# A change to a kernel

A Trainium2 kernel in raw Bass. Each change is traced through the code before it is run; then its result is given, and at the end why.

## The inputs

The reference program's inputs, by name, type and shape:

~~~text
x: float32 [8, 512, 256]
ctx_1024: float32 [8, 512, 256]
L0_xattn_Wq: float32 [256, 256]
L0_xattn_bq: float32 [256]
L0_xattn_Wk: float32 [256, 256]
L0_xattn_bk: float32 [256]
L0_xattn_Wv: float32 [256, 256]
L0_xattn_bv: float32 [256]
L0_xattn_Wo: float32 [256, 256]
L0_xattn_bo: float32 [256]
L0_ffn_W1: float32 [8, 1024, 256]
L0_ffn_b1: float32 [8, 1024]
L0_ffn_W2: float32 [8, 256, 1024]
L0_ffn_b2: float32 [8, 256]
~~~

## The kernel

This version passes the check below. Parts that the changes do not touch are left out, as marked.

~~~python
from contextlib import ExitStack
import concourse.bass as bass
from concourse import mybir
F32 = mybir.dt.float32
F32R = mybir.dt.float32r
ALU = mybir.AluOpType
ACT = mybir.ActivationFunctionType
AX = mybir.AxisListType
P = 128
B = 8
S = 512
D = 256
H = 16
HD = D // H
INTER = 1024
C = S // P
F = D // P
# ... lines 18 to 25 stand in the diff
HALF = 64
KN, KS = HALF - 1, HALF
PAIRS = H // 2
LAST = B - 1
B2_STEPS = 11
WQ, WK, WV, WO = range(4)
SPLITS = ((0, 0), (1, 0), (0, 1))
# ... lines 33 to 43 stand in the diff
QK_BANKS, WO_BANKS, V_BANKS = CHAIN_BANKS[:4], CHAIN_BANKS[4:6], CHAIN_BANKS[6:]
YT_BANKS = (1, 2)
# ... lines 46 to 56 stand in the diff
EVEN_AT = (19, 49)
MASK_AT = (29, 60)
HI_AT = (8, 13, 17, 20)
LO_AT = (9, 15, 19, 21)
W21_HI_AT = (2, 4)
B2_AT = 3
W21_LO_AT = (3, 4)
ATTN_AT = (51, 15)
# ... lines 65 to 81 stand in the diff
LAST_SUMS_BANK, LAST_INV_BANK = 3, 7
LAST_YT_BANKS = (4, 5)
LAST_Z_BANKS = (0, 1, 3, 7)
LAST_WARM_BANK = 3
def xattn_ffn(nc, x, xT, ctxT, wqT, bq, wkT, bk, wvT, bv, woT, bo, w1, b1, w2T, b2, out):
    with ExitStack() as stack:
        def sb(name, shape, dt=F32):
            return stack.enter_context(nc.sbuf_tensor(name, shape, dt))
        def pb(name):
            return stack.enter_context(nc.psum_tensor(name, [P, S], F32))
        def sem(name):
            return stack.enter_context(nc.semaphore(name))
        ident = sb("ident", [P, P])
        ones = sb("ones", [P, P])
        pick = sb("pick", [P, 4, 2])
# ... lines 97 to 105 left out
        x_in = sb("x_in", [P, C, D])
        ctx_hi = sb("ctx_hi", [P, F, S], F32R)
        ctx_lo = sb("ctx_lo", [P, F, S], F32R)
# ... lines 109 to 115 stand in the diff
        normedT_lo = sb("normedT_lo", [P, F, S], F32R)
        stats = [sb(f"stats{i}", [P, C, 6]) for i in range(2)]
        mean_var = [sb(f"mean_var{i}", [P, C, 2]) for i in range(2)]
        var_eps = [sb(f"var_eps{i}", [P, C]) for i in range(2)]
        norm_in = [sb(f"norm_in{i}", [P, 2, C]) for i in range(2)]
        rstd = [norm_in[i][:, 0, :] for i in range(2)]
        shift = [norm_in[i][:, 1, :] for i in range(2)]
        hi = sb("hi", [P, 2, 2, S], F32R)
        lo = sb("lo", [P, 2, 2, S], F32R)
        qs = sb("qs", [P, PAIRS, S], F32R)
        ks = sb("ks", [P, PAIRS, S], F32R)
        v_nat = sb("v_nat", [P, C, D])
# ... lines 128 to 134 stand in the diff
        odd_sum = sb("odd_sum", [P, S])
        sums = sb("sums", [P, 32])
        inv_small = sb("inv_small", [P, 32])
        inv_sum = sb("inv_sum", [P, S])
        attnT_hi = sb("attnT_hi", [P, 2, S], F32R)
        attnT_lo = sb("attnT_lo", [P, 2, S], F32R)
# ... lines 141 to 146 left out
        b2_all = [sb(f"b2_all{i}", [P, D]) for i in range(2)]
        w21_hi = [sb(f"w21_hi{i}", [P, F, D], F32R) for i in range(2)]
# ... lines 149 to 154 stand in the diff
        pv_bank = pb("pv")
        misc = [pb("misc0"), pb("misc1"), pb("misc2")]
        misc += st_bank + nat_bank + [pv_bank]
# ... lines 158 to 163 stand in the diff
        stacked = [sem(f"stacked{g}") for g in range(QUADS)]
        max_rows = sem("max_rows")
# ... lines 166 to 172 left out
        dve_set = sem("dve_set")
# ... lines 174 to 176 left out
        pv_done = sem("pv_done")
        maxT_done = sem("maxT_done")
        xT_done = sem("xT_done")
# ... lines 180 to 183 left out
        xn_ready = sem("xn_ready")
# ... lines 185 to 187 left out
        qk_first = sem("qk_first")
        qk_done = sem("qk_done")
        v_done = sem("v_done")
# ... lines 191 to 198 left out
        yT_done = sem("yT_done")
        z_done = sem("z_done")
        w21_done = sem("w21_done")
        exp_done = sem("exp_done")
        xT_ready = sem("xT_ready")
        yT_ready = sem("yT_ready")
        hi_ready = sem("hi_ready")
        yT_hi = sem("yT_hi")
        ctx_hi_ready = sem("ctx_hi_ready")
# ... lines 208 to 214 left out
        b2_ready = sem("b2_ready")
        w21_ready = sem("w21_ready")
        max_done = sem("max_done")
        lo_ready = sem("lo_ready")
        max_ready = sem("max_ready")
        v_ready = sem("v_ready")
# ... lines 221 to 225 left out
        aggr_done = [sem("xaggr_done"), sem("yaggr_done")]
        root_step = [sem("xroot_step"), sem("yroot_step")]
        rstd_ready = [sem("xrstd_ready"), sem("yrstd_ready")]
        norm_ready = [sem("xnorm_ready"), sem("ynorm_ready")]
        v_stacked = sem("v_stacked")
        attn_ready = sem("attn_ready")
        ctx_ready = sem("ctx_ready")
# ... lines 233 to 249 left out
                  ((nc.sync, "sp"), (nc.vector, "dve"), (nc.gpsimd, "pool"), (nc.tensor, "pe"))}
# ... lines 251 to 254 left out
        def st_of(u, prep):
            return (st_bank + nat_bank)[u % 4] if not prep and u >= LAST_ST else st_bank[u % 2]
# ... lines 257 to 265 left out
        def wait(eng, s, value):
            if not (isinstance(value, int) and value <= 0):
                eng.wait_ge(s, value)
        def wait_apart(eng, s, value):
            wait(eng, s, value)
            if not isinstance(value, int):
                eng.sem_inc(passed[eng.engine], 1)
# ... lines 273 to 282 left out
        def _(sp):
            def load_x(b):
                wait_apart(sp, stat_done[0], 4 * b)
                sp.dma_start(x_in[:, :, :], x[b].rearrange("(p c) d -> p c d", c=C)).then_inc(x_loaded, 16)
# ... lines 287 to 289 left out
            def save_ln(b):
                wait_apart(sp, rstd_ready[0], b + 1)
                wait_apart(sp, ln_ready, 16 * (b - 1))
                sp.dma_start(ln_dram.rearrange("t (p c) -> p t c", c=C), norm_in[0][:, :, :]).then_inc(ln_saved, 16)
# ... lines 294 to 299 stand in the diff
                sp.dma_start(ctx_in[:, :, :], ctxT[b].rearrange("f p s -> p f s")).then_inc(ctx_loaded, 16)
            def load_y(b):
                wait_apart(sp, stored, 32 * b)
                sp.dma_start(y[:, :, :], x[b].rearrange("(c p) d -> p c d", p=P)).then_inc(y_loaded, 16)
            def load_ffn(b, half):
                if half == 0:
                    wait_apart(sp, w21_done, b)
                    wait_apart(sp, b2_part_ready, b)
                part = slice(4 * half, 4 * half + 4)
                sp.dma_start(w1_in[:, part, :],
                             w1[b].rearrange("(p o) d -> p o d", o=OC)[:, part, :]).then_inc(ffn_loaded, 16)
                sp.dma_start(w2_in[:, part, :],
                             w2T[b].rearrange("(p o) d -> p o d", o=OC)[:, part, :]).then_inc(ffn_loaded, 16)
            def load_bias(b):
                sp.dma_start(b1_in[:, :], b1[b].rearrange("(p o) -> p o", o=OC)).then_inc(ffn_loaded, 16)
                sp.dma_start(b2_in[:, :], b2[b].rearrange("(a d) -> a d", a=1)).then_inc(ffn_loaded, 16)
            def stack_keys(b, g, order=QK_ORDER):
                wait_apart(sp, st_done, UNITS * (b - 1) + 16 * g + 16)
                wait_apart(sp, lo_ready, 4 * b + order.index((1, g // 2)) + 1)
                spread_heads(ks, 1, g)
            def stack_queries(b, g, order=QK_ORDER):
                wait_apart(sp, st_done, UNITS * (b - 1) + 16 * g + 16)
                wait_apart(sp, lo_ready, 4 * b + order.index((0, g // 2)) + 1)
                spread_heads(qs, 0, g)
            def spread_slot(dst, which, g, slot):
                rows = slice(64 * (g % 2), 64 * (g % 2) + 64)
                src = (hi, lo)[SLOTS[slot][which]]
                sp.dma_start(dst[slot:P:4, 2 * g:2 * g + 2, :].bitcast(F32),
                             src[rows, which, g // 2, :].bitcast(F32)).then_inc(stacked[g], 16)
# ... lines 329 to 331 left out
            def store_max(b, g):
                wait_apart(sp, max_ready, 4 * b + g + 1)
                wait_apart(sp, st_done, UNITS * (b - 1) + 16 * g + 16)
                dst = qs[KN:P:HALF, 2 * g:2 * g + 2, :].bitcast(F32)
                sp.dma_start(dst.rearrange("a h (c t) -> a (h c) t", c=C),
                             max_hi[:, :].bitcast(F32)).then_inc(max_rows, 16)
# ... lines 338 to 362 left out
            def turn(b, odd, post, prep, load):
# ... lines 364 to 374 left out
                if load:
                    load_xT(b + 2)
                if prep:
                    stack_keys(b + 1, 0)
# ... lines 379 to 389 stand in the diff
                    stack_keys(b + 1, 1)
                    stack_queries(b + 1, 1)
                gather_sums(b, 0)
                if load:
                    load_ctx(b + 2)
# ... lines 395 to 400 stand in the diff
                if post:
                    store_out(b - 1, 0)
                    store_out(b - 1, 1)
                if prep:
                    store_max(b + 1, 0)
# ... lines 406 to 408 left out
            sp.dma_start(x_in[:, :, :], x[0].rearrange("(c p) d -> p c d", p=P)).then_inc(x_loaded, 16)
            load_ctx(0)
            load_w(WK, wkT, const_k)
            sp.dma_start(bqk[:, 1, :], bk).then_inc(const_k, 16)
            load_w(WQ, wqT, const_q)
            sp.dma_start(bq_in[:, :], bq).then_inc(const_q, 16)
            load_w(WV, wvT, const_in)
# ... lines 416 to 446 stand in the diff
            sp.wait_ge(stored, 32 * B)
        @block.tensor
        def _(pe):
            mm = nc.tensor.matmul
            def rows(t):
                return slice(HALF * t, HALF * t + HALF)
            def stay_warm(n, bank):
                for _ in range(n):
                    mm(misc[bank][:, 0:P], ones[:, :], ident[:, :], start=True, stop=True)
# ... lines 456 to 463 left out
            def st(b, u, prep):
# ... lines 465 to 469 left out
                wait(pe, exp_done, UNITS * b + u - (3 if not prep and u >= LAST_ST + 2 else 1))
                mm(st_of(u, prep)[:, :], ks[rows(jp), 2 * g + jj, kc * P:(kc + 1) * P], qs[rows(jp), 2 * g + jj, :],
                   start=True, stop=True).then_inc(st_done, 1)
            def pv(b, n):
                g, kc = n // 4, n % 4
# ... lines 475 to 479 left out
                    else:
                        wait(pe, odd_copied, pair)
# ... lines 482 to 488 stand in the diff
                for n, (i, j) in enumerate(SPLITS):
                    last = mm(dst, left[i], right[j], start=start and n == 0, stop=stop and n == 2)
                return last
            def halves(pair, *index):
                return [t[index] for t in pair]
            ALL = slice(None)
            def transposeT(bank, f):
                for c in range(C):
                    last = nc.tensor.transpose(misc[bank][:, c * P:(c + 1) * P],
# ... lines 498 to 504 stand in the diff
                                   halves(src, ALL, f, ALL), start=(f == 0), stop=(f == F - 1))
                last.then_inc(qk_first, 1)
            def first_v(c, bank):
                for f in range(F):
                    last = product(misc[bank][:, (c % 2) * D:(c % 2 + 1) * D],
                                   halves((ctx_hi, ctx_lo), ALL, f, slice(c * P, (c + 1) * P)),
                                   halves((w_hi, w_lo), ALL, WV, f, ALL), start=(f == 0), stop=(f == F - 1))
                return last
# ... lines 513 to 550 left out
            def link_begin(b, k, post, prep):
                if prep:
                    if k == 0:
                        wait(pe, ctx_ready, b + 2)
# ... lines 555 to 562 stand in the diff
                        wait(pe, lo_ready, 4 * (b + 1) + k - 2)
                    if k == 6:
                        wait(pe, lo_ready, 4 * (b + 1) + 4)
                        wait(pe, max_ready, 4 * b + 3)
                if post:
                    if k == 4:
                        wait(pe, attn_ready, 2 * b - 1)
                        wait(pe, w21_ready, b + 1)
                        if prep:
                            wait(pe, b2_ready, b + 1)
                    if k == 5:
# ... lines 574 to 579 stand in the diff
                    wait(pe, qk_half, 4 * b + i + 1)
# ... lines 581 to 596 left out
            def z_step(b, odd, n):
# ... lines 598 to 600 left out
                for k in range(3):
                    for t in range(2):
                        half = t ^ phase
# ... lines 604 to 623 left out
            def w21_step(b, n, with_b2):
# ... lines 625 to 638 left out
            def w21_begin(b, post):
                wait(pe, ffn_loaded, 96 * (b + 2))
                wait(pe, max_ready, 4 * b + 4)
                wait(pe, lo_ready, 4 * (b + 1) + 3)
# ... lines 643 to 648 stand in the diff
                        w21_step(b, n, prep)
# ... lines 650 to 662 stand in the diff
                            if prep:
                                wait(pe, lo_ready, 4 * (b + 1) + 4)
                            wait_apart(pe, max_done, UNITS * b + 48)
                        maxT_half(b, 2, t)
                for n, at in enumerate(YT_UNITS):
                    if post and at == u:
                        if n == 0:
                            wait(pe, y_ready, 2 * b)
                            wait(pe, max_ready, 4 * b + 3)
                            if prep:
                                wait(pe, v_ready, 2 * (b + 1) + 1)
                            wait_apart(pe, norm_ready[1], 4 * b)
# ... lines 675 to 695 left out
                for t, at in enumerate(MAXT_UNITS[0]):
                    if prep and at == u:
                        if t == 0:
                            wait(pe, v_ready, 2 * (b + 1) + 1)
# ... lines 700 to 703 left out
            def turn(b, odd, post, prep, load):
                for u in range(UNITS):
# ... lines 706 to 708 left out
                    for n, at in enumerate(PV_UNITS):
                        if post and at == UNITS + u:
                            pv(b - 1, n)
                    for n, at in enumerate(PV_UNITS):
# ... lines 713 to 751 stand in the diff
            for n, at in enumerate(PV_UNITS):
                if at >= UNITS:
                    pv(LAST, n)
            pe.wait_ge(last_comb, 1)
            pe.wait_ge(exp_done, UNITS * B)
# ... lines 757 to 760 left out
            pe.wait_ge(attn_ready, 2 * LAST + 1)
            pe.wait_ge(max_done, UNITS * B)
            pe.wait_ge(out_ready, 2 * LAST)
# ... lines 764 to 783 left out
            for f in range(F):
                transposeT(LAST_YT_BANKS[f], f).then_inc(yT_done, 1)
            stay_warm(6, 6)
            for c in range(C):
                for f in range(F):
                    if c == 0:
                        pe.wait_ge(yT_ready, 2 * LAST + f + 1)
# ... lines 791 to 793 left out
        def _(act):
            def exp(b, u, prep):
# ... lines 796 to 803 stand in the diff
            def yT_copy(b, f):
                wait(act, yT_done, b + 1)
# ... lines 806 to 812 stand in the diff
            def hi_half(b, i):
                which, m = QK_ORDER[i]
# ... lines 815 to 817 left out
                act.activation(hi[:, which, m, :], misc[QK_BANKS[i]][:, :], ACT.Identity,
                               bias=bqk[:, which, m:m + 1]).then_inc(hi_ready, 1)
            def even_quad(b, pair):
                n = 2 * b + pair
                wait(act, pv_done, 16 * b + 8 * pair + 4)
                wait(act, sums_in, 32 * n)
                act.activation(even_sum[:, :], pv_bank[:, :], ACT.Copy).then_inc(even_out, 1)
            def mask_even(b, pair):
# ... lines 826 to 828 left out
                act.activation(even_ctx[:, :], even_sum[:, :], ACT.Copy,
                               scale=half_lo[:, 0:1]).then_inc(even_masked, 1)
# ... lines 831 to 836 left out
            def normalise(which, src, c0, c1):
                for c in range(c0, c1):
                    act.activation(normed[:, c, :], src[:, c, :], ACT.Identity, bias=shift[which][:, c:c + 1],
                                   scale=rstd[which][:, c:c + 1]).then_inc(norm_ready[which], 1)
            def b2_copy(b, odd):
                wait(act, w21_done, b + 1)
                wait(act, yb_ready, b - 1)
                act.activation(b2_all[odd][:, :], misc[W21_BANKS[0]][:, D:2 * D], ACT.Copy).then_inc(b2_ready, 1)
            def w21_copy(b, odd, f):
                wait(act, w21_done, b + 1)
                wait(act, z_done, b - 1)
                act.activation(w21_hi[odd][:, f, :], misc[W21_BANKS[f]][:, 0:D], ACT.Copy).then_inc(w21_hi_ready, 1)
            def ctx_split(b):
# ... lines 850 to 859 stand in the diff
                wait(act, divided, n + 1)
                wait(act, wo_done, 2 * b)
                act.activation(attnT_hi[:, pair, :], pair_ctx[:, :], ACT.Copy).then_inc(attn_hi_ready, 1)
            def turn(b, odd, post, prep, load):
                for u in range(UNITS):
# ... lines 865 to 876 stand in the diff
                        if prep and at == u:
                            hi_half(b + 1, i)
                    for pair, at in enumerate(EVEN_AT):
# ... lines 880 to 884 left out
                    if not prep and u == 57:
                        wait(act, sums_in, 32 * (2 * b + 1))
                        wait(act, odd_out, 2 * b + 1)
                        act.activation(odd_sum[:, :], even_sum[:, :], ACT.Copy,
                                       scale=half_hi[:, 0:1]).then_inc(last_even, 1)
                    if u == ODD_AT[0]:
                        odd_quad(b, 0)
                    for c, at in enumerate(NORM_AT):
# ... lines 893 to 903 stand in the diff
                        x_split(b + 2)
                    if load and u == CTX_SPLIT_AT:
# ... lines 906 to 935 stand in the diff
            act.wait_ge(rstd_ready[1], B)
            normalise(1, y, 3, C)
            act.wait_ge(z_done, LAST)
            for f in range(F):
                act.wait_ge(yT_done, LAST + f + 1)
                act.activation(normedT_hi[:, f, :], misc[LAST_YT_BANKS[f]][:, :], ACT.Copy).then_inc(yT_hi, 1)
        @block.vector
        def _(dve):
# ... lines 944 to 956 left out
            def statistics(which, src, c0, c1):
                for c in range(c0, c1):
                    dve.bn_stats(stats[which][:, c, :], src[:, c, :]).then_inc(stat_done[which], 1)
            def aggregate(which, b):
                wait(dve, stat_done[which], 4 * b + 4)
                wait_apart(dve, rstd_ready[which], b)
                for c in range(C):
                    dve.bn_aggr(mean_var[which][:, c, :], stats[which][:, c, :]).then_inc(aggr_done[which], 1)
            def lo_part(b, i, order, bank):
                which, m = order[i]
                wait(dve, hi_ready, 4 * b + i + 1)
                dve.scalar_tensor_tensor(lo[:, which, m, :], misc[bank][:, :], bqk[:, which, m:m + 1],
                                         hi[:, which, m, :].bitcast(F32), ALU.add,
                                         ALU.subtract).then_inc(lo_ready, 1)
            def rest(dst, src, hi_part, done):
                dve.tensor_tensor(dst, src, hi_part.bitcast(F32), ALU.subtract).then_inc(done, 1)
# ... lines 973 to 979 left out
            def w21_rest(b, odd, f, with_b2):
# ... lines 981 to 988 left out
            def w_rest(w):
                wait(dve, w_hi_ready, (WK, WQ, WV, WO).index(w) + 1)
                dve.scalar_tensor_tensor(w_lo[:, w], w_in[:, w], SCALE if w == WQ else 1.0,
                                         w_hi[:, w].bitcast(F32), ALU.mult, ALU.subtract).then_inc(w_ready, 1)
            def v_copy(b, half, bank):
                wait(dve, v_done, 2 * b + half + 1)
                wait(dve, v_stacked, 4 * b)
                dve.tensor_tensor(v_nat[:, 2 * half:2 * half + 2, :],
                                  misc[bank][:, :].rearrange("p (c d) -> p c d", c=2), bv_all[:, :, :].to_broadcast([P, 2, D]),
                                  ALU.add).then_inc(v_ready, 1)
# ... lines 999 to 1025 left out
            def turn(b, odd, post, prep, load):
                for u in range(UNITS):
                    for row, n in nats_of(b, u, post, prep):
                        row_max(row, n)
                    for c, at in enumerate(STATS_AT):
                        if load and at == u:
                            if c == 0:
                                wait(dve, x_loaded, 16 * (b + 3))
                                wait(dve, aggr_done[0], 4 * (b + 2))
                            statistics(0, x_in, c, c + 1)
                    if load and u == AGGR_AT[0]:
                        aggregate(0, b + 2)
                    if post:
                        if u == JOIN_AT[1]:
                            join(b - 1, 1)
# ... lines 1041 to 1048 stand in the diff
                        if prep and at == u:
                            lo_part(b + 1, i, QK_ORDER, QK_BANKS[i])
                    if u == MAX_AT[2]:
                        max_halves(b, 2)
                    for half, at in enumerate(Y_AT):
# ... lines 1054 to 1069 left out
                    for half, at in enumerate(OUT_AT):
                        if post and at == u:
# ... lines 1072 to 1080 stand in the diff
            dve.tensor_reduce(half_hi[:, :], halves[:, 1], AX.XY, ALU.add).then_inc(dve_set, 1)
# ... lines 1082 to 1113 stand in the diff
            dve.scalar_tensor_tensor(odd_sum[:, :], pv_bank[:, :], half_lo[:, 0:1], odd_sum[:, :],
                                     ALU.mult, ALU.add).then_inc(last_comb, 1)
            dve.wait_ge(even_masked, 2 * B)
            dve.wait_ge(attn_ready, 2 * LAST + 1)
            dve.scalar_tensor_tensor(pair_ctx[:, :], pv_bank[:, :], half_hi[:, 0:1], even_ctx[:, :],
                                     ALU.mult, ALU.add).then_inc(odd_out, 1)
            dve.wait_ge(last_sums, 1)
            dve.wait_ge(inv_saved, 32 * (2 * LAST + 1))
            dve.reciprocal(inv_small[:, :], misc[LAST_SUMS_BANK][:, 0:32]).then_inc(recip_ready, 1)
            dve.wait_ge(recip_ready, 2 * B)
            dve.tensor_copy(even_sum[:, :].rearrange("p (k i) -> p k i", i=HD),
                            inv_small[:, :].unsqueeze(2).to_broadcast([P, 32, HD])).then_inc(last_recip, 1)
            dve.wait_ge(last_inv, 1)
            dve.wait_ge(odd_out, 2 * B)
            dve.wait_ge(wo_done, 2 * LAST)
            dve.tensor_tensor(pair_ctx[:, :], pair_ctx[:, :], misc[LAST_INV_BANK][:, :],
                              ALU.mult).then_inc(divided, 1)
# ... lines 1131 to 1133 left out
            dve.wait_ge(aggr_done[1], 4 * LAST)
# ... lines 1135 to 1138 left out
                dve.wait_ge(last_y, c + 1)
                dve.bn_stats(stats[1][:, c, :], y[:, c, :]).then_inc(stat_done[1], 1)
# ... lines 1141 to 1146 stand in the diff
            for f in range(F):
                yT_rest(LAST, f, LAST_YT_BANKS[f])
            for c in range(C):
# ... lines 1150 to 1154 left out
        def _(pool):
            def inverse_root(which, b):
                wait(pool, aggr_done[which], 4 * b + 4)
                if which:
                    wait_apart(pool, norm_ready[1], 4 * b)
# ... lines 1160 to 1173 left out
            def v_stack(b, g):
                wait(pool, v_ready, 2 * b + 2)
                wait_apart(pool, pv_done, 16 * (b - 1) + 4 * g + 4)
                at = 16 * (g % 2)
                pool.tensor_copy(vs[:, :, 4 * g:4 * g + 4, at:at + 16],
                                 v_nat[:, :, 64 * g:64 * g + 64].rearrange("p c (h d) -> p c h d", h=4))\
                    .then_inc(v_stacked, 1)
# ... lines 1181 to 1190 left out
            def ctx_rest(b):
                wait(pool, ctx_hi_ready, b + 1)
                pool.tensor_tensor(ctx_lo[:, :, :], ctx_in[:, :, :], ctx_hi[:, :, :].bitcast(F32),
                                   ALU.subtract).then_inc(ctx_ready, 1)
            def x_norm(b):
                wait(pool, xT_loaded, 16 * b)
                wait(pool, ln_ready, 16 * b)
                pool.tensor_tensor(xT_in[:, :, :], xT_in[:, :, :], ln_bc[:, 0:1, :].to_broadcast([P, F, S]),
                                   ALU.mult).then_inc(xn_step, 1)
                wait(pool, xn_step, b)
                pool.tensor_tensor(xT_in[:, :, :], xT_in[:, :, :], ln_bc[:, 1:2, :].to_broadcast([P, F, S]),
                                   ALU.add).then_inc(xn_ready, 1)
            def x_rest(b):
                wait(pool, xT_hi_ready, b)
                pool.tensor_tensor(xT_lo[:, :, :], xT_in[:, :, :], xT_hi[:, :, :].bitcast(F32),
                                   ALU.subtract).then_inc(xT_ready, 1)
# ... lines 1207 to 1217 left out
            def b2_parts(b):
# ... lines 1219 to 1237 left out
            def turn(b, odd, post, prep, load):
                if post:
                    v_stack(b, 3)
                    divide(b - 1, 1)
# ... lines 1242 to 1251 stand in the diff
                    v_stack(b + 1, 0)
                    v_stack(b + 1, 1)
# ... lines 1254 to 1263 stand in the diff
            pool.wait_ge(pool_set, 1)
            pool.affine_select(out=ident[:, :], in_=ident[:, :], compare_op=ALU.not_equal, fill=1.0, base=0,
                               pattern=[[-1, P]], channel_multiplier=1).then_inc(pool_set, 1)
            pool.wait_ge(pool_set, 3)
            pool.memset(qs[:, :, :].bitcast(F32), 0.0).then_inc(rows_set, 1)
# ... lines 1269 to 1283 stand in the diff
def kernel(**inputs):
    import numpy as np
# ... lines 1286 to 1317 left out
~~~

## The check

Each version is built for the chip and then run in the instruction-level simulator with its race detector on. The run must end, and the outputs must be finite and agree with the reference within bounds. A version can fail by a data race, a semaphore race, a deadlock, NaN or inf, wrong values, a read of memory that it has not written, or a refusal by the build. The simulator fills memory that was never written with NaN and refuses most reads of bytes that still belong to an earlier tile.

## Change 1, to the kernel above

~~~diff
--- before.py
+++ after.py
@@ -18,8 +18,9 @@
 OC = INTER // P
 QUADS = H // 4
 UNITS = QUADS * 16
-LEAD = 28
-FIRST_LEAD = 26
+LEAD = 24
+FIRST_LEAD = 21
+PROBS = 4
 EPS = 1e-5
 SCALE = float(HD) ** -0.5
 SLOTS = ((0, 0), (1, 0), (0, 1))
@@ -33,11 +34,10 @@
 ST_HEADS = ((0, 0), (0, 1), (1, 0), (1, 1))
 NAT_HEADS = ((0, 1), (0, 0), (1, 1), (1, 0))
 STACKS = 2 * len(SLOTS) * 16
-FIRST_ORDER = ((1, 0), (1, 1), (0, 0), (0, 1))
 QK_ORDER = ((1, 0), (0, 0), (1, 1), (0, 1))
-FIRST_BANKS = (0, 1, 5, 6)
+FIRST_BANKS = (0, 1, 3, 4)
 FIRST_XT_BANKS = (3, 4)
-FIRST_V_BANKS = (2, 7)
+FIRST_V_BANKS = (0, 7)
 CHAIN = (("qk", 0), ("qk", 1), ("qk", 2), ("qk", 3), ("wo", 0), ("wo", 1), ("v", 0), ("v", 1))
 LINKS = len(CHAIN)
 CHAIN_BANKS = (2, 0, 1, 2, 0, 1, 2, 0)
@@ -46,11 +46,11 @@
 Z_BANKS = (1, 2)
 W21_BANKS = (0, 1)
 MAXT_BANKS = (2, 1, 2, 0)
-CHAIN_UNITS = ((2, 2, 3, 3, 4, 4), (5, 6, 7, 7, 7, 8), (10, 10, 11, 11, 11, 12), (14, 15, 15, 15, 15, 15), (18, 19, 19, 19, 19, 20), (21, 22, 22, 23, 24, 24), (27, 27, 27, 27, 28, 28), (29, 30, 30, 31, 31, 31), (34, 34, 35, 35, 36, 36))
+CHAIN_UNITS = ((2, 2, 3, 3, 4, 4), (5, 6, 7, 7, 7, 8), (12, 12, 12, 13, 13, 13), (14, 15, 15, 15, 15, 15), (18, 19, 19, 19, 19, 20), (21, 22, 22, 23, 24, 24), (27, 27, 27, 27, 28, 28), (29, 30, 30, 31, 31, 31), (34, 34, 35, 35, 36, 36))
 YT_UNITS = (36, 36, 36, 36, 38, 38, 39, 39)
 Z_UNITS = (43, 43, 43, 43, 47, 47, 47, 48)
 W21_UNITS = (51, 51, 52, 52, 52, 53, 55, 55, 59, 59, 60, 63, 63, 63, 63, 66)
-MAXT_UNITS = ((54, 55), (6, 7), (23, 24), (39, 40))
+MAXT_UNITS = ((57, 58), (9, 10), (25, 26), (41, 42))
 PV_UNITS = tuple(4 * n + 5 for n in range(16))
 ODD_AT = (35, 1)
 JOIN_AT = (37, 2)
@@ -65,17 +65,23 @@
 NORM_AT = (33, 33, 34, 34)
 YT_HI_AT = (39, 40)
 YT_LO_AT = (40, 41)
-X_SPLIT_AT = 47
-FIRST_X_SPLIT_AT = 1
+X_SPLIT_AT = 60
+FIRST_X_SPLIT_AT = 3
 CTX_SPLIT_AT = 45
 STATS_AT = (13, 13, 14, 14)
 AGGR_AT = (15, 29)
 INVERT_AT = (43, 7)
-MAX_AT = (57, 9, 24, 43)
+MAX_AT = (59, 10, 26, 43)
 Y_AT = (25, 28)
 V_AT = (33, 36)
 OUT_AT = (49, 53)
-FIRST_W21_AT = (3, 4, 5, 6, 7, 8, 9, 10, 11, 12, 13, 14, 15, 16, 19, 20)
+FIRST_W21_UNITS = (20, 20, 21, 21, 21, 22, 22, 23, 23, 23, 24, 24, 25, 25, 26, 26)
+FIRST_W21_HI_AT = (27, 28)
+FIRST_B2_AT = 27
+FIRST_W21_LO_AT = (28, 28)
+FIRST_CTX_SPLIT_AT = 0
+FIRST_V_AT = (2, 4)
+FIRST_WARM = 6
 FIRST_MAXT_BANK = 3
 LAST_ST = 44
 LAST_WO_BANKS = (4, 5, 6, 2)
@@ -109,7 +115,6 @@
         ctx_in = sb("ctx_in", [P, F, S])
         normed = sb("normed", [P, C, D])
         xT_in = sb("xT_in", [P, F, S])
-        ln_bc = sb("ln_bc", [P, 2, S])
         xT_hi = sb("xT_hi", [P, F, S], F32R)
         xT_lo = sb("xT_lo", [P, F, S], F32R)
         normedT_hi = sb("normedT_hi", [P, F, S], F32R)
@@ -128,7 +133,7 @@
         vs = sb("vs", [P, C, H, 32])
         neg_max = sb("neg_max", [P, 2, P])
         max_hi = sb("max_hi", [16, P], F32R)
-        probs = [sb(f"probs{i}", [P, 4, S]) for i in range(2)]
+        probs = [sb(f"probs{i}", [P, 4, S]) for i in range(PROBS)]
         even_ctx = sb("even_ctx", [P, S])
         even_sum = sb("even_sum", [P, S])
         pair_ctx = sb("pair_ctx", [P, S])
@@ -149,6 +154,7 @@
         w21_lo = [sb(f"w21_lo{i}", [P, F, D], F32R) for i in range(2)]
         inv_dram = nc.dram_tensor("inv_dram", (4, 2, S), F32, kind="Internal").ap()
         ln_dram = nc.dram_tensor("ln_dram", (2, S), F32, kind="Internal").ap()
+        ln_bc = normed[:, :, :].rearrange("p (t c) d -> p t (c d)", t=2)
         w_in = probs[0][:, :, :].rearrange("p w (f d) -> p w f d", f=F)
         st_bank = [pb("st0"), pb("st1")]
         nat_bank = [pb("nat0"), pb("nat1")]
@@ -158,6 +164,7 @@
         const_k = sem("const_k")
         const_q = sem("const_q")
         const_in = sem("const_in")
+        ks_set = sem("ks_set")
         x_loaded = sem("x_loaded")
         ctx_loaded = sem("ctx_loaded")
         ffn_loaded = sem("ffn_loaded")
@@ -294,6 +301,10 @@
             def spread_ln(b):
                 wait_apart(sp, ln_saved, 16 * b)
                 wait_apart(sp, xn_ready, b - 1)
+                if isinstance(b, int) and b == 1:
+                    wait(sp, xT_done, 2)
+                else:
+                    wait_apart(sp, yT_done, b - 2)
                 sp.dma_start(ln_bc[:, :, :], ln_dram.unsqueeze(0).to_broadcast([P, 2, S])).then_inc(ln_ready, 16)
             def load_ctx(b):
                 wait_apart(sp, ctx_ready, b)
@@ -379,11 +390,13 @@
                     stack_queries(b + 1, 0)
                 if load:
                     save_ln(b + 2)
-                    spread_ln(b + 2)
+                if not post:
+                    load_ffn(0, 0)
+                    load_ffn(0, 1)
+                    load_bias(0)
+                store_max(b, 2)
                 if prep:
                     load_ffn(b + 1, 0)
-                store_max(b, 2)
-                if prep:
                     load_ffn(b + 1, 1)
                     load_bias(b + 1)
                 if prep:
@@ -395,6 +408,8 @@
                 save_inverse(b, 0)
                 store_max(b, 3)
                 spread_inverse(b, 0)
+                if load:
+                    spread_ln(b + 2)
                 if prep:
                     stack_keys(b + 1, 2)
                     stack_queries(b + 1, 2)
@@ -416,31 +431,32 @@
             sp.dma_start(bv_all[:, 0, :], bv.partition_broadcast(P)).then_inc(const_in, 16)
             sp.dma_start(bo_all[:, :], bo.partition_broadcast(P)).then_inc(const_in, 16)
             load_w(WO, woT, const_in)
-            load_ffn(0, 0)
-            load_ffn(0, 1)
-            load_bias(0)
             load_xT(1)
-            sp.wait_ge(dve_set, 3)
+            sp.wait_ge(dve_set, 1)
+            sp.wait_ge(ks_set, 1)
             sp.dma_start(ks[KN:P:HALF, :, :].bitcast(F32), ones[0:64, :]).then_inc(ones_in, 16)
             sp.wait_ge(norm_ready[0], 4)
             load_x(1)
             sp.wait_ge(rows_set, 1)
-            for g in range(QUADS):
-                if g == 3:
-                    load_ctx(1)
-                    store_max(0, 0)
-                stack_keys(0, g, FIRST_ORDER)
-                if g == 0:
-                    sp.wait_ge(hi_ready, FIRST_ORDER.index((0, 0)) + 1)
-                    spread_slot(qs, 0, g, 0)
-                    spread_slot(qs, 0, g, 2)
-                    sp.wait_ge(lo_ready, FIRST_ORDER.index((0, 0)) + 1)
-                    spread_slot(qs, 0, g, 1)
-                else:
-                    stack_queries(0, g, FIRST_ORDER)
-                if g == 1:
-                    save_ln(1)
-                    spread_ln(1)
+            sp.wait_ge(hi_ready, QK_ORDER.index((1, 0)) + 1)
+            spread_slot(ks, 1, 0, 0)
+            spread_slot(ks, 1, 0, 1)
+            sp.wait_ge(lo_ready, QK_ORDER.index((1, 0)) + 1)
+            spread_slot(ks, 1, 0, 2)
+            sp.wait_ge(hi_ready, QK_ORDER.index((0, 0)) + 1)
+            spread_slot(qs, 0, 0, 0)
+            spread_slot(qs, 0, 0, 2)
+            sp.wait_ge(lo_ready, QK_ORDER.index((0, 0)) + 1)
+            spread_slot(qs, 0, 0, 1)
+            stack_keys(0, 1)
+            stack_queries(0, 1)
+            save_ln(1)
+            spread_ln(1)
+            load_ctx(1)
+            store_max(0, 0)
+            for g in (2, 3):
+                stack_keys(0, g)
+                stack_queries(0, g)
             turns(sp, turn)
             store_out(LAST, 0)
             store_out(LAST, 1)
@@ -482,7 +498,7 @@
                 wait(pe, exp_done, UNITS * b + 4 * n + 4)
                 for j in range(4):
                     last = mm(pv_bank[32 * j:32 * j + 32, :], vs[:, kc, 4 * g + j, :],
-                              probs[n % 2][:, j, :], start=(kc == 0), stop=(kc == 3),
+                              probs[n % PROBS][:, j, :], start=(kc == 0), stop=(kc == 3),
                               tile_position=(0, 32 * j), skip_group_check=True)
                 last.then_inc(pv_done, 1)
             def product(dst, left, right, start=True, stop=True):
@@ -498,7 +514,7 @@
                                                normed[:, c, f * P:(f + 1) * P], ident[:, :])
                 return last
             def first_qk(i, bank):
-                which, m = FIRST_ORDER[i]
+                which, m = QK_ORDER[i]
                 src, w = ((xT_hi, xT_lo), WQ) if which == 0 else ((ctx_hi, ctx_lo), WK)
                 for f in range(F):
                     last = product(misc[bank][:, :], halves((w_hi, w_lo), ALL, w, f, slice(m * P, (m + 1) * P)),
@@ -555,8 +571,9 @@
                         wait(pe, max_ready, 4 * b + 1)
                     if k == 1:
                         wait(pe, xT_ready, b + 1)
-                        wait(pe, w21_ready, b + 1)
-                        wait(pe, b2_ready, b + 1)
+                        if post:
+                            wait(pe, w21_ready, b + 1)
+                            wait(pe, b2_ready, b + 1)
                     if k == 2:
                         wait(pe, max_ready, 4 * b + 2)
                     if k in (3, 4, 5):
@@ -574,6 +591,9 @@
                         wait(pe, max_ready, 4 * b + 2)
                     if k == 7:
                         wait(pe, y_ready, 2 * b - 1)
+                elif k == 7:
+                    wait(pe, w21_ready, 1)
+                    wait(pe, b2_ready, 1)
             def link_swap(b, k, post, prep):
                 kind, i = CHAIN[k]
                 if kind == "qk" and prep:
@@ -643,6 +663,10 @@
                 wait(pe, v_ready, 2 * (b + 1) + 2)
                 if post:
                     wait(pe, out_ready, 2 * b - 1)
+            def first_w21_begin():
+                wait(pe, ffn_loaded, 96)
+                wait(pe, max_ready, 2)
+                wait(pe, lo_ready, 4 + 3)
             def jobs(b, odd, u, post, prep, load):
                 for n, at in enumerate(W21_UNITS):
                     if post and at == UNITS + u:
@@ -650,13 +674,19 @@
                 for t, at in enumerate(MAXT_UNITS[1]):
                     if at == u:
                         if t == 0:
-                            wait(pe, w21_ready, b + 1)
+                            if post:
+                                wait(pe, w21_ready, b + 1)
                             wait_apart(pe, max_done, UNITS * b + 32)
                         maxT_half(b, 1, t)
                 for k in range(LINKS + 1):
                     for n, at in enumerate(CHAIN_UNITS[k]):
                         if at == u:
                             chain_step(b, k, n, post, prep)
+                for n, at in enumerate(FIRST_W21_UNITS):
+                    if not post and at == u:
+                        if n == 0:
+                            first_w21_begin()
+                        w21_step(0, n, True)
                 for t, at in enumerate(MAXT_UNITS[2]):
                     if at == u:
                         if t == 0:
@@ -713,39 +743,45 @@
                         if at == u:
                             pv(b, n)
                     jobs(b, odd, u, post, prep, load)
+                    if not post and u < PV_UNITS[0]:
+                        stay_warm(1, 7)
             pe.wait_ge(pool_set, 3)
-            pe.wait_ge(dve_set, 2)
+            pe.wait_ge(dve_set, 1)
             stay_warm(24, 7)
+            pe.wait_ge(norm_ready[0], 4)
+            for f in range(F):
+                transposeT(FIRST_XT_BANKS[f], f).then_inc(xT_done, 1)
             pe.wait_ge(ctx_ready, 1)
             pe.wait_ge(w_ready, 1)
             first_qk(0, FIRST_BANKS[0])
-            pe.wait_ge(norm_ready[0], 4)
-            for f in range(F):
-                transposeT(FIRST_XT_BANKS[f], f).then_inc(xT_done, 1)
-            first_qk(1, FIRST_BANKS[1])
             pe.wait_ge(first_xT, 2)
             pe.wait_ge(w_ready, 2)
-            for i in (2, 3):
+            for i in (1, 2, 3):
                 first_qk(i, FIRST_BANKS[i])
+            pe.wait_ge(lo_ready, 1)
             pe.wait_ge(w_ready, 3)
-            for c in range(C):
-                last = first_v(c, FIRST_V_BANKS[c // 2])
-                if c % 2:
-                    last.then_inc(v_done, 1)
-            pe.wait_ge(lo_ready, 4)
-            pe.wait_ge(dve_set, 6)
-            pe.wait_ge(v_ready, 2)
+            for c in range(2):
+                last = first_v(c, FIRST_V_BANKS[0])
+            last.then_inc(v_done, 1)
+            pe.wait_ge(lo_ready, 2)
+            pe.wait_ge(ks_set, 1)
             for n in range(FIRST_LEAD):
                 nat(0, n, first_nat_of(n))
-                for k, at in enumerate(FIRST_W21_AT):
-                    if at == n:
-                        if k == 0:
-                            pe.wait_ge(ffn_loaded, 96)
-                        w21_step(0, k, True)
+                if n in FIRST_V_AT:
+                    last = first_v(2 + FIRST_V_AT.index(n), FIRST_V_BANKS[1])
+                    if n == FIRST_V_AT[1]:
+                        last.then_inc(v_done, 1)
+                else:
+                    stay_warm(2, 1)
                 if n == 17:
                     wait(pe, max_done, 16)
+                    pe.wait_ge(lo_ready, 3)
+                    pe.wait_ge(dve_set, 6)
                     nc.tensor.transpose(misc[FIRST_MAXT_BANK][:, 0:P], neg_max[:, 0, :],
                                         ident[:, :]).then_inc(maxT_done, 1)
+            stay_warm(FIRST_WARM, 1)
+            pe.wait_ge(v_ready, 2)
+            pe.wait_ge(lo_ready, 4)
             pe.wait_ge(rows_set, 2)
             pe.wait_ge(ones_in, 16)
             turns(pe, turn)
@@ -796,8 +832,8 @@
                 kc, j = u // 4, u % 4
                 wait(act, st_done, UNITS * b + u + 1)
                 if j == 0:
-                    wait(act, pv_done, 16 * b + kc - 1)
-                act.activation(probs[kc % 2][:, j, :], st_of(u, prep)[:, :], ACT.Exp).then_inc(exp_done, 1)
+                    wait(act, pv_done, 16 * b + kc - (PROBS - 1))
+                act.activation(probs[kc % PROBS][:, j, :], st_of(u, prep)[:, :], ACT.Exp).then_inc(exp_done, 1)
             def first_xT_copy(f):
                 act.wait_ge(xT_done, f + 1)
                 act.activation(xT_hi[:, f, :], misc[FIRST_XT_BANKS[f]][:, :], ACT.Copy).then_inc(first_xT_hi, 1)
@@ -806,7 +842,7 @@
                 wait(act, z_done, b)
                 act.activation(normedT_hi[:, f, :], misc[YT_BANKS[f]][:, :], ACT.Copy).then_inc(yT_hi, 1)
             def first_hi_half(i):
-                which, m = FIRST_ORDER[i]
+                which, m = QK_ORDER[i]
                 act.wait_ge(qk_first, i + 1)
                 act.activation(hi[:, which, m, :], misc[FIRST_BANKS[i]][:, :], ACT.Identity,
                                bias=bqk[:, which, m:m + 1]).then_inc(hi_ready, 1)
@@ -850,10 +886,14 @@
                 wait(act, ctx_loaded, 16 * (b + 1))
                 wait(act, v_done, 2 * b)
                 wait(act, qk_done, 4 * (b - 1))
+                if isinstance(b, int) and b == 1:
+                    wait(act, qk_first, 4)
                 act.activation(ctx_hi[:, :, :], ctx_in[:, :, :], ACT.Copy).then_inc(ctx_hi_ready, 1)
             def x_split(b):
                 wait(act, xn_ready, b)
                 wait(act, qk_done, 4 * (b - 1))
+                if isinstance(b, int) and b == 1:
+                    wait(act, qk_first, 4)
                 act.activation(xT_hi[:, :, :], xT_in[:, :, :], ACT.Copy).then_inc(xT_hi_ready, 1)
             def attn_split(b, pair):
                 n = 2 * b + pair
@@ -865,12 +905,16 @@
                     exp(b, u, prep)
                     if post and u == ODD_AT[1]:
                         odd_quad(b - 1, 1)
-                    if u == W21_HI_AT[0]:
-                        w21_copy(b, odd, 0)
-                    if prep and u == B2_AT:
+                    for f, at in enumerate(W21_HI_AT):
+                        if post and at == u:
+                            w21_copy(b, odd, f)
+                    if post and prep and u == B2_AT:
                         b2_copy(b, odd)
-                    if u == W21_HI_AT[1]:
-                        w21_copy(b, odd, 1)
+                    for f, at in enumerate(FIRST_W21_HI_AT):
+                        if not post and at == u:
+                            w21_copy(0, 0, f)
+                    if not post and u == FIRST_B2_AT:
+                        b2_copy(0, 0)
                     if post and u == ATTN_AT[1]:
                         attn_split(b - 1, 1)
                     for i, at in enumerate(HI_AT):
@@ -893,11 +937,14 @@
                         if post and at == u:
                             if c == 0:
                                 wait(act, yT_done, b - 1)
+                                wait(act, xn_ready, b + 1 if prep else LAST)
                                 wait(act, rstd_ready[1], b)
                             normalise(1, y, c, c + 1)
                     for f, at in enumerate(YT_HI_AT):
                         if post and at == u:
                             yT_copy(b - 1, f)
+                    if not post and u == FIRST_CTX_SPLIT_AT:
+                        ctx_split(1)
                     if not post and u == FIRST_X_SPLIT_AT:
                         x_split(1)
                     if load and u == X_SPLIT_AT:
@@ -906,30 +953,33 @@
                         ctx_split(b + 2)
                     if u == ATTN_AT[0]:
                         attn_split(b, 0)
-            act.wait_ge(dve_set, 2)
+            act.wait_ge(dve_set, 1)
             act.activation(even_ctx[:, 0:P], ones[:, :], ACT.Exp)
+            for half in range(2):
+                part = slice(half * PAIRS // 2, (half + 1) * PAIRS // 2)
+                last = act.activation(ks[:, part, :], ones[:, 0:1].unsqueeze(2).to_broadcast([P, PAIRS // 2, S]), ACT.Copy,
+                                      scale=0.0)
+            last.then_inc(ks_set, 1)
             ctx_split(0)
             act.wait_ge(const_k, CONSTS_QK)
             act.activation(w_hi[:, WK], w_in[:, WK], ACT.Copy).then_inc(w_hi_ready, 1)
+            act.wait_ge(rstd_ready[0], 1)
+            normalise(0, x_in, 0, 2)
             act.wait_ge(const_q, CONSTS_QK)
             act.activation(w_hi[:, WQ], w_in[:, WQ], ACT.Copy, scale=SCALE).then_inc(w_hi_ready, 1)
             act.activation(bqk[:, 0, :], bq_in[:, :], ACT.Copy, scale=SCALE).then_inc(act_set, 1)
-            act.wait_ge(rstd_ready[0], 1)
-            normalise(0, x_in, 0, C)
+            for f in range(F):
+                first_xT_copy(f)
             act.wait_ge(act_set, 1)
             first_hi_half(0)
-            for f in range(F):
-                first_xT_copy(f)
             first_hi_half(1)
-            first_hi_half(2)
             act.wait_ge(const_in, CONSTS)
             act.activation(w_hi[:, WV], w_in[:, WV], ACT.Copy).then_inc(w_hi_ready, 1)
+            first_hi_half(2)
             act.activation(w_hi[:, WO], w_in[:, WO], ACT.Copy).then_inc(w_hi_ready, 1)
             first_hi_half(3)
-            act.wait_ge(dve_set, 5)
+            act.wait_ge(dve_set, 4)
             act.wait_ge(w_ready, 4)
-            act.wait_ge(qk_first, 4)
-            ctx_split(1)
             turns(act, turn)
             attn_split(LAST, 1)
             act.wait_ge(yT_done, LAST)
@@ -1041,8 +1091,11 @@
                         if u == INVERT_AT[1]:
                             invert(b - 1, 1)
                     for f, at in enumerate(W21_LO_AT):
-                        if at == u:
+                        if post and at == u:
                             w21_rest(b, odd, f, prep)
+                    for f, at in enumerate(FIRST_W21_LO_AT):
+                        if not post and at == u:
+                            w21_rest(0, 0, f, True)
                     if u == MAX_AT[1]:
                         max_halves(b, 1)
                     for i, at in enumerate(LO_AT):
@@ -1072,9 +1125,8 @@
                             out_half(b - 1, half, Z_BANKS[half])
                     if u == MAX_AT[0] and prep:
                         max_halves(b + 1, 0)
+            dve.memset(ones[:, :], 1.0).then_inc(dve_set, 1)
             dve.memset(neg_max[:, :, :], 0.0).then_inc(dve_set, 1)
-            dve.memset(ones[:, :], 1.0).then_inc(dve_set, 1)
-            dve.memset(ks[:, :, :].bitcast(F32), 0.0).then_inc(dve_set, 1)
             dve.wait_ge(pool_set, 3)
             halves = ident[:, :].rearrange("p (j h d) -> p h j d", j=4, h=2)
             dve.tensor_reduce(half_lo[:, :], halves[:, 0], AX.XY, ALU.add).then_inc(dve_set, 1)
@@ -1082,32 +1134,39 @@
             dve.wait_ge(x_loaded, 16)
             statistics(0, x_in, 0, C)
             aggregate(0, 0)
-            dve.tensor_copy(pick[:, :, 0], halves[:, 1, :, 0])
+            dve.wait_ge(aggr_done[0], 4)
+            dve.wait_ge(root_step[0], 2)
+            for c in range(2, C):
+                dve.tensor_scalar(normed[:, c, :], x_in[:, c, :], mean_var[0][:, c, 0:1], rstd[0][:, c:c + 1],
+                                  ALU.subtract, ALU.mult).then_inc(norm_ready[0], 1)
+            w_rest(WK)
+            dve.tensor_copy(pick[:, :, 0], halves[:, 1, :, 0]).then_inc(dve_set, 1)
             dve.tensor_copy(pick[:, :, 1], halves[:, 0, :, 0]).then_inc(dve_set, 1)
-            w_rest(WK)
-            dve.wait_ge(ctx_hi_ready, 1)
-            rest(ctx_lo[:, :, :], ctx_in[:, :, :], ctx_hi[:, :, :], ctx_ready)
             w_rest(WQ)
             dve.wait_ge(act_set, 1)
-            lo_part(0, 0, FIRST_ORDER, FIRST_BANKS[0])
             for f in range(F):
                 first_xT_rest(f)
-            lo_part(0, 1, FIRST_ORDER, FIRST_BANKS[1])
-            lo_part(0, 2, FIRST_ORDER, FIRST_BANKS[2])
+            lo_part(0, 0, QK_ORDER, FIRST_BANKS[0])
+            lo_part(0, 1, QK_ORDER, FIRST_BANKS[1])
             w_rest(WV)
-            lo_part(0, 3, FIRST_ORDER, FIRST_BANKS[3])
-            w_rest(WO)
-            for half in range(2):
-                v_copy(0, half, FIRST_V_BANKS[half])
+            lo_part(0, 2, QK_ORDER, FIRST_BANKS[2])
+            lo_part(0, 3, QK_ORDER, FIRST_BANKS[3])
             dve.wait_ge(x_loaded, 32)
             dve.wait_ge(aggr_done[0], 4)
-            statistics(0, x_in, 0, C)
-            aggregate(0, 1)
             for n in range(FIRST_LEAD):
                 row_max(0, n, first_nat_of(n))
+                if n < C:
+                    statistics(0, x_in, n, n + 1)
+                if n == C:
+                    aggregate(0, 1)
+                if n == 5:
+                    v_copy(0, 0, FIRST_V_BANKS[0])
+                if n == 7:
+                    v_copy(0, 1, FIRST_V_BANKS[1])
                 if n == 18:
                     dve.wait_ge(maxT_done, 1)
                     dve.tensor_copy(max_hi[:, :], misc[FIRST_MAXT_BANK][0:16, 0:P]).then_inc(max_ready, 1)
+            w_rest(WO)
             turns(dve, turn)
             dve.wait_ge(pv_done, 16 * B)
             dve.wait_ge(last_even, 1)
@@ -1141,6 +1200,7 @@
             aggregate(1, LAST)
             dve.wait_ge(root_step[1], 3 * LAST + 2)
             dve.wait_ge(yT_done, LAST)
+            dve.wait_ge(xn_ready, LAST)
             for c in range(3):
                 dve.tensor_scalar(normed[:, c, :], y[:, c, :], mean_var[1][:, c, 0:1], rstd[1][:, c:c + 1],
                                   ALU.subtract, ALU.mult).then_inc(last_norm, 1)
@@ -1242,10 +1302,11 @@
                     attn_rest(b - 1, 1)
                 if load:
                     inverse_root(0, b + 2)
-                    x_norm(b + 2)
                 if post:
                     inverse_root(1, b - 1)
                     add_b2(b - 1, 1 - odd)
+                if not post:
+                    b2_parts(0)
                 if prep:
                     b2_parts(b + 1)
                 if prep:
@@ -1254,10 +1315,12 @@
                 divide(b, 0)
                 attn_rest(b, 0)
                 if load:
-                    x_rest(b + 2)
+                    x_norm(b + 2)
                     ctx_rest(b + 2)
                 if prep:
                     v_stack(b + 1, 2)
+                if load:
+                    x_rest(b + 2)
                 add_bo(b)
             pool.memset(ident[:, :], 0.0).then_inc(pool_set, 1)
             pool.memset(neg_half[:, :], -0.5).then_inc(pool_set, 1)
@@ -1269,15 +1332,17 @@
             pool.wait_ge(rows_set, 1)
             inverse_root(0, 0)
             pool.wait_ge(rstd_ready[0], 1)
+            ctx_rest(0)
             pool.memset(vs[:, :, :, :], 1.0).then_inc(rows_set, 1)
             pool.wait_ge(rows_set, 2)
-            b2_parts(0)
+            inverse_root(0, 1)
             pool.wait_ge(const_in, CONSTS)
-            for g in range(QUADS):
-                v_stack(0, g)
-            inverse_root(0, 1)
+            v_stack(0, 0)
+            v_stack(0, 1)
+            x_norm(1)
+            v_stack(0, 2)
+            v_stack(0, 3)
             ctx_rest(1)
-            x_norm(1)
             x_rest(1)
             turns(pool, turn)
             inverse_root(1, LAST)
~~~

### Trace

1. Hunks in order.
   - LEAD 28→24, FIRST_LEAD 26→21, PROBS=4.
   - FIRST_ORDER is dropped. FIRST_BANKS becomes (0,1,3,4) and FIRST_V_BANKS (0,7).
   - CHAIN_UNITS k=2, MAXT_UNITS, MAX_AT and X_SPLIT_AT move. FIRST_W21_*, FIRST_V_AT and FIRST_WARM are new.
   - `ln_bc` becomes a view of `normed`. `probs` has four slots. `ks_set` is new.
   - SP: `spread_ln` gains waits and moves; the batch 0 FFN loads move into turn 0; the prologue is reordered.
   - PE: probs index, w21 waits, first w21 at units 20-26, prologue order, warm matmuls.
   - ACT: exp wait, `ctx_split(1)` and `x_split(1)` waits, ks zeroing, prologue order.
   - DVE: half of the first normalise, `v_copy` and statistics inside the nat loop, `w_rest(WO)` late.
   - Pool: `ctx_rest(0)`, `x_norm`, `x_rest` and `b2_parts(0)` move.

2. Space. `probs` grows by 2 × 4·512·4 = 16 KiB and `ln_bc` gives back 4 KiB, so the net is +12 KiB per partition. The printed tiles and the evident w/y/FFN tiles come to about 202 KiB. The Trainium skill's SBUF page gives about 208 KiB usable. Two groups of allocations are left out, so no exact total can be formed. No overflow is shown.

3. Probs ring. At kc=0..2 of batch 0 the wait is non-positive. At kc=3 it is `pv_done >= 0`; at kc=4 it is >= 1, the pv of slot 0. At kc=15 it is 16b+12, the pv of kc=11, also slot 3. Since 16 mod 4 = 0, the next batch continues the ring. `w_in` lives in slot 0. Its last reader is `w_rest(WO)`, now after the nat loop, and ACT still has `act.wait_ge(w_ready, 4)` before `turns`. Closed.

4. `dve_set` now counts ones 1, neg_max 2, half_lo 3, half_hi 4, pick 5 and 6. ACT's wait of 4 covers both halves. SP's and PE's wait of 1 covers `ones`. PE waits for 6 before the transpose of neg_max. ACT writes ks as slices 0:4 and 4:8 with 1·0.0, after `dve_set >= 1`, and increments on the second. The Trainium skill's PSUM page calls ScalarE's queue strict FIFO. SP waits `ks_set` before the ones rows and the spreads. Ones rows 63 and 127 are not in slots 0-2 of a stride of 4.

5. Does the DVE normalise read an unready rstd? It waits `aggr_done[0] >= 4` and `root_step[0] >= 2`. The tail uses `3 * LAST + 2` for the same operand, which at batch 0 is 2. Both engines increment `norm_ready[0]`, but the waits require 4 = 2+2, so all increments are needed. `load_x(1)` waits for 4, which protects x_in. The next `inverse_root(0,1)` waits `aggr_done >= 8`, downstream of that load, which protects rstd and shift.

6. First PSUM banks.
   - xT uses 3 and 4. qk0 uses 0.
   - PE waits `first_xT >= 2` before qk2 and qk3 refill 3 and 4.
   - V half 0 refills bank 0 after `lo_ready >= 1`.
   - Warm matmuls touch bank 1 after `lo_ready >= 2`.
   - The max transpose uses bank 3 after `lo_ready >= 3`.
   - V half 1 uses bank 7. Its two starts are sequential complete groups, so clearing the bits costs nothing.
   - `stay_warm(1, 7)` in units 0-4 follows `v_ready >= 2` and precedes pv at unit 5.
   - The bank of `first_nat_of` is left out. Banks 5, 6 and 2 are idle throughout.

7. Do nats 0-20 need later projections? They are quads 0 and 1, both m=0. QK_ORDER gives (1,0) and (0,0) at indices 0 and 1, so `lo_ready >= 2` is enough. Prologue cycles: DVE n=7 needs `v_done` 2 from PE n=4. DVE n=18 needs the PE transpose at n=17, which needs max_done 16 and lo_ready 3, both earlier. Aggregate at n=4 feeds Pool, then `save_ln(1)`, `spread_ln(1)` and `x_norm(1)`. No back edge.

8. The alias `ln_bc` = `normed`; two rows of 512 floats map exactly onto 4×256.
   - spread_ln(1) waits `xT_done >= 2`, so PE has read normed.
   - spread_ln(2) in turn 0 waits `xn_ready >= 1`.
   - Turn 1's normalise waits `xn_ready >= 2`, after x_norm(2) read it. spread_ln(3) waits `yT_done >= 1`, after y0's transpose in that turn.
   - Turn 6: the wait is 7, and x_norm(7) ran in turn 5. Turn 7 uses LAST=7, and the DVE tail waits `xn_ready >= LAST`.
   
   Both writers are fenced.

9. Could the SP position of spread_ln deadlock? In turn b it stands after `spread_inverse(b, 0)` (unit 43 or later) and waits for yT at units 36-39. Pool then runs x_norm after attn_rest and ACT splits at 60. Pool's x_rest follows v_stack(b+1,2), which needs pv n=11 at unit 49. All are forward.

10. ctx_hi and xT_hi overwrites. ctx_split(1) waits `v_done >= 2` and `qk_first >= 4`; x_split(1) waits `qk_first >= 4`. ctx_lo and xT_lo follow through the hi semaphores. PE at unit 2 needs ctx_ready 2; ACT's split after exp 0 supplies it. PE at unit 5 needs xT_ready 1, supplied by ACT unit 3.

11. First w21. SP loads batch 0 after save_ln(2). PE at unit 20 waits ffn_loaded 96, max_ready 2 and lo_ready 7. Banks 0 and 1 are then free, because qk1 and qk2 were read by lo parts 6 and 7. Copies come at 27 and 28. Link 7, at unit 29 on bank 0, waits `w21_ready` and `b2_ready` 1, through the `elif` of `if post`. Load of FFN 1 waits w21_done 1 and b2_part_ready 1, then w21_begin asks 192. Pool does b2_parts(0) before b2_parts(1). No cycle.

12. MAXT with LEAD 24: 9+24=33≥32, 25+24=49≥48, 41+24=65≥64, 57+24=81≥80. In turn 0 the lead begins at 21; the catch-up in `nats_of` is left out, and 9 units must recover about two nats. Bank 1 at 9-10 precedes link 2 at 12, which waits max_ready 4b+2. Bank 2 at 25-26 precedes link 6, which waits 4b+3.

13. The printed lines show no fault. The riskiest new access is the DMA into normed through `ln_bc`, closed by `wait_apart(sp, yT_done, b - 2)` together with `wait(act, xn_ready, b + 1 if prep else LAST)`. Residual doubt lies in the hidden nat schedule, the hidden nat banks and the space total. The forecast is a pass.

Verdict before the run: it passes the check (chance of passing: 75 in 100).

### Result

The version passed the check.

## Why change 1 passed

A near version deadlocked:

~~~text
DeadlockException: Deadlock detected!
simulate(): machine quiescent with 9 timeline(s) still parked — deadlock:
  Core 0: PE waits for DVE, DVE waits for PE.
  The program has branches, so an instruction said to be still to come may never run.
  Core 0: PE is stuck at I-1207 (EventSemaphore, just before kernel.py:540): max_ready (Sem165) is 1 and must be >= 2. DVE I-7115 (TensorCopy, kernel.py:1006) would add 1, but comes 2 instructions after I-7112, where DVE is stuck; 22 more instructions would add to it.
[cut]
~~~

From that version to this one:

~~~diff
--- before.py
+++ after.py
@@ -47,5 +47,5 @@
 W21_BANKS = (0, 1)
 MAXT_BANKS = (2, 1, 2, 0)
-CHAIN_UNITS = ((2, 2, 3, 3, 4, 4), (5, 6, 7, 7, 7, 8), (10, 10, 11, 11, 11, 12), (14, 15, 15, 15, 15, 15), (18, 19, 19, 19, 19, 20), (21, 22, 22, 23, 24, 24), (27, 27, 27, 27, 28, 28), (29, 30, 30, 31, 31, 31), (34, 34, 35, 35, 36, 36))
+CHAIN_UNITS = ((2, 2, 3, 3, 4, 4), (5, 6, 7, 7, 7, 8), (12, 12, 12, 13, 13, 13), (14, 15, 15, 15, 15, 15), (18, 19, 19, 19, 19, 20), (21, 22, 22, 23, 24, 24), (27, 27, 27, 27, 28, 28), (29, 30, 30, 31, 31, 31), (34, 34, 35, 35, 36, 36))
 YT_UNITS = (36, 36, 36, 36, 38, 38, 39, 39)
 Z_UNITS = (43, 43, 43, 43, 47, 47, 47, 48)
@@ -72,5 +72,5 @@
 AGGR_AT = (15, 29)
 INVERT_AT = (43, 7)
-MAX_AT = (59, 11, 27, 44)
+MAX_AT = (59, 10, 26, 43)
 Y_AT = (25, 28)
 V_AT = (33, 36)
~~~

The place most easily broken is the handshake between PE link 2 and `max_halves(b, 1)`. PE holds `if k == 2: wait(pe, max_ready, 4 * b + 2)`, and DVE supplies that count only after its own row maxima of the same unit.

In the near version the third `CHAIN_UNITS` group starts at 10 and `MAX_AT[1]` is 11. PE therefore waits in unit 10 for an increment that DVE's turn puts in unit 11. There DVE first runs `row_max(row, n)`, likely on a product that PE issues only beyond the blocked link. The message fits batch 0: `max_ready` is 1 and must be 2, and TensorCopy I-7115 stands just past I-7112, where DVE is stuck. `MAXT_UNITS[1]` is (9, 10), and in `jobs` those halves precede the chain, so the transposes were already issued. That I-7112 is a row maximum is likely; the message does not name its wait.

Here the group `(12, 12, 12, 13, 13, 13)` and `MAX_AT = (59, 10, 26, 43)` put the DVE copy two units before the wait. Link 6 likewise starts at 27 and needs `4 * b + 3`, supplied at 26. The passing kernel had 9 before 10 and 24 before 27. The rule comes from the code: in-order streams and blocking waits. The message confirms it.

The trace in hindsight. The forecast was right, but the deciding pair was not tested. Step 12 checks leads and banks, "Bank 1 at 9-10 precedes link 2 at 12, which waits max_ready 4b+2", and never sets DVE's `MAX_AT[1]` = 10 against 12.
Step 6: "Banks 5, 6 and 2 are idle throughout" is unsupported and likely false. `misc += st_bank + nat_bank + [pv_bank]` makes 5 and 6 the nat banks, and 21 nats run in that prologue.
Step 4 rests the first ks slice's completion on a strict FIFO queue, which the page states as queue order.
Step 10 names the wrong supplier: ACT's splits give only the hi parts, and `ctx_ready` and the `xT_ready` increment come from Pool's `ctx_rest(1)` and `x_rest(1)`, which stand before Pool's `turns` and wait for those splits. The conclusion holds.
Step 2's 202 KiB, step 6's nat banks and step 12's catch-up rest on left-out lines; the pass settles that space suffices and the schedule does not lock. It settles nothing about the chip.

To carry over. When a statically unrolled per-unit schedule moves, compare for each semaphore the unit of the waiting engine with the unit of the incrementing one. Include what the incrementing engine must first receive in its own unit, besides bank order and lead counts.
